# A change to a kernel

A Trainium2 kernel in raw Bass. Each change is traced through the code before it is run; then its result is given, and at the end why.

## The inputs

The reference program's inputs, by name, type and shape:

~~~text
x: float32 [16, 112, 512]
ctx_2048: float32 [16, 375, 512]
L0_attn_gamma: float32 [512]
L0_attn_beta: float32 [512]
L0_attn_W1: float32 [128, 512]
L0_attn_b1: float32 [128]
L0_attn_W2: float32 [64, 128]
L0_attn_b2: float32 [64]
L0_attn_W3: float32 [1, 64]
L0_attn_b3: float32 [1]
L0_attn_Wqkv: float32 [192, 512]
L0_attn_bqkv: float32 [192]
L0_attn_Wout: float32 [512, 64]
L0_attn_bout: float32 [512]
L0_xattn_Wq: float32 [512, 512]
L0_xattn_bq: float32 [512]
L0_xattn_Wkv: float32 [512, 1024]
L0_xattn_bkv: float32 [1024]
L0_xattn_Wp: float32 [512, 512]
L0_xattn_bp: float32 [512]
L0_ffn_w1: float32 [1408, 512]
L0_ffn_w2: float32 [1408, 512]
L0_ffn_w3: float32 [512, 1408]
~~~

## The kernel

This version passes the check below. Parts that the changes do not touch are left out, as marked.

~~~python
from contextlib import ExitStack
import numpy as np
import concourse.bass as bass
from concourse import mybir
ALU = mybir.AluOpType
ACT = mybir.ActivationFunctionType
F32 = mybir.dt.float32
BF16 = mybir.dt.bfloat16
FP16 = mybir.dt.float16
U16 = mybir.dt.uint16
X = mybir.AxisListType.X
ds = bass.ds
B, S, D = 16, 112, 512
ROWS = B * S
P = 128
RT = ROWS // P
DC = D // P
F1, F2 = 128, 64
SH, SD = 32, 2
SK = SH * SD
TOP = max(1, int(S * 0.1))
GI = 8
NG = S // GI
# ... lines 24 to 26 left out
KEYS = B * CTX
H, HD = 16, 32
KT = 125
NKT = KEYS // KT
NEXP = 3
MAGIC = 1.5 * 2.0 ** 23
FFN = 1408
MC = FFN // P
class Chain:
    def __init__(self, eng, sem, base=0):
        self.eng, self.sem, self.base, self.n = eng, sem, base, 0
    def link(self, ins, carrier=None):
        self.n += 1
        ins.then_inc(self.sem, 1)
        self.eng.wait_ge(self.sem, self.base + self.n)
        if carrier is not None:
            self.eng.memset(carrier, 0.0)
def rstd_newton(dve, chain, rstd, var, tmp):
    chain.link(dve.tensor_tensor(tmp, var, rstd, ALU.mult))
# ... lines 46 to 56 stand in the diff
        def pb(name, shape, dt=F32):
            return ctx.enter_context(nc.psum_tensor("p1_" + name, shape, dt))
        def sem(name):
            return ctx.enter_context(nc.semaphore("p1_" + name))
        xa = sb("xa", [S, B * D])
        w1 = sb("w1", [P, DC, F1])
        wqkv = sb("wqkv", [P, DC, 3 * SK])
        gamma, beta = sb("gamma", [P, DC]), sb("beta", [P, DC])
# ... lines 65 to 75 stand in the diff
        stats = sb("stats", [S, B * 6])
        mv = sb("mv", [S, B, 2])
        var, mean, rstd, tmp = (sb(n, [S, B]) for n in ("var", "mean", "rstd", "tmp"))
# ... lines 79 to 82 left out
        qkv = sb("qkv", [S, 2, 3 * SK])
# ... lines 84 to 91 stand in the diff
        wait_col = sb("wait_col", [S, 1])
        rest, rest2 = sb("rest", [S, S]), sb("rest2", [S, S])
        mask = sb("mask", [S, S], BF16)
# ... lines 95 to 100 left out
        ao = sb("ao", [S, P])
# ... lines 102 to 108 stand in the diff
        s_in = sem("s_in")
        s_w3z, s_w3g, s_aoz, s_stat, s_sqrt = sem("s_w3z"), sem("s_w3g"), sem("s_aoz"), sem("s_stat"), sem("s_sqrt")
        s_pc, s_prep, s_start = sem("s_pc"), sem("s_prep"), sem("s_start")
        s_xn, s_xT, s_xnT, s_hq, s_hb, s_hn, s_kvp = (sem(n) for n in ("s_xn", "s_xT", "s_xnT", "s_hq", "s_hb", "s_hn", "s_kvp"))
        s_pairv, s_paira, s_mm1, s_u, s_mm2 = (sem(n) for n in ("s_pairv", "s_paira", "s_mm1", "s_u", "s_mm2"))
# ... lines 114 to 121 stand in the diff
            (wqkv[:], a["WqkvT"].rearrange("(c p) f -> p c f", p=P)),
            (gamma[:], a["gamma"]),
            (beta[:], a["beta"]),
            (b1[:], a["b1"].rearrange("(p a) -> p a", a=1)),
# ... lines 126 to 134 stand in the diff
        def schedule(eng_steps, pair_step, last=None):
            for g in range(NG):
                pair_step(g)
                for at, step in eng_steps:
                    if at == g:
# ... lines 140 to 145 stand in the diff
                for half in range(2):
# ... lines 147 to 151 left out
        def _(sp):
            for out, src in loads:
                sp.dma_start(out, src).then_inc(s_in, 16)
            sp.wait_ge(s_w3z, 2)
# ... lines 156 to 166 stand in the diff
            dve.memset(w3g[:], 0.0).then_inc(s_w3z, 1)
            dve.sem_inc(s_mask, 1)
            dve.memset(ao[:], 0.0).then_inc(s_aoz, 1)
# ... lines 170 to 177 stand in the diff
            dve.wait_ge(s_stat, B)
            for b in range(B):
                dve.bn_aggr(mv[:, b, :], stats[:, 6 * b:6 * b + 6]).then_inc(s_stat, 1)
            dve.wait_ge(s_stat, 2 * B)
# ... lines 182 to 191 left out
            def project(b, par):
# ... lines 193 to 198 left out
                c.link(dve.tensor_tensor(kvr[:, 0, :], kv, kvp[:, par, 0, :], ALU.subtract))
                c.link(dve.tensor_copy(kvp[:, par, 1, :], kvr[:, 0, :]))
# ... lines 201 to 207 stand in the diff
                c.link(dve.max(best[:, 8:16], rest[:]))
                c.link(dve.memset(best[:, TOP:16], FLOOR), wait_col[:])
                c.link(dve.match_replace(rest2[:], best[:, 8:16], rest[:], FLOOR))
                dve.tensor_scalar(mask[:], rest2[:], FLOOR, None, ALU.is_equal).then_inc(s_mask, 1)
# ... lines 212 to 241 left out
            def run(b, par, post, prep):
# ... lines 243 to 253 left out
                else:
                    def pairs(g):
                        if g == 0:
                            dve.wait_ge(s_hn, b + 1)
# ... lines 258 to 264 stand in the diff
                    schedule(steps, pairs)
# ... lines 266 to 277 left out
        def _(act):
# ... lines 279 to 299 left out
            def run(b, par, post, prep):
# ... lines 301 to 305 left out
                if isinstance(b, int) and b == B:
                    for _, step in steps:
                        step()
                    return
# ... lines 310 to 316 stand in the diff
                def relus(g):
                    if g == 0:
                        act.wait_ge(s_hn, b + 1)
                        act.wait_ge(s_hb, b + 1)
                        for ahead in range(AHEAD):
                            pairs(ahead)
# ... lines 323 to 331 stand in the diff
            act.wait_ge(s_in, LOADED)
# ... lines 333 to 336 left out
        def _(pe):
# ... lines 338 to 346 left out
            def hqkv(b):
# ... lines 348 to 352 left out
                for c in range(DC):
                    ins = pe.matmul(ps_hq[0:S, 256:256 + 3 * SK], xnT[:, c, :], wqkv[:, c, :],
# ... lines 355 to 369 stand in the diff
            def gather(par, lo, signal):
# ... lines 371 to 386 left out
            def run(b, par, post, prep):
# ... lines 388 to 398 left out
                def layer2(g):
                    pe.wait_ge(s_pairv, NG * b + g + 1)
                    pe.wait_ge(s_paira, NG * b + g + 1)
                    if g >= 2 or not isinstance(b, int) or b > 0:
                        pe.wait_ge(s_u, NG * b + g - 1)
                    half = GI // 2 * S
                    for side in range(2):
# ... lines 406 to 417 stand in the diff
def layer_norm_rows(dve, c, y, stats, mv, mean, rstd, var, tmp, s_var, s_sqrt, sqrts):
# ... lines 419 to 422 left out
    dve.tensor_scalar(var[:], mv[:, :, 1], EPS, None, ALU.add).then_inc(s_var, 1)
    dve.wait_ge(s_var, sqrts)
# ... lines 425 to 431 stand in the diff
        def pb(name, shape, dt=F32):
# ... lines 433 to 442 stand in the diff
        qf, qn = sb("qf", [P, H, HD]), sb("qn", [P, H, HD])
        qi = sb("qi", [P, 2, D], BF16)
        am, rq = sb("am", [P, H]), sb("rq", [P, H])
# ... lines 446 to 467 stand in the diff
            sp.dma_start(qT_dram.rearrange("(c p) n -> p c n", p=P), qT[:]).then_inc(s["st"], 16)
# ... lines 469 to 475 stand in the diff
                    .then_inc(s["o"], 1)
            def queries(t):
                pe.wait_ge(s["tT"], t + 1)
# ... lines 479 to 501 left out
        def _(act):
            act.wait_ge(s["var"], 1)
            act.activation(tmp[:], var[:], ACT.Sqrt).then_inc(s["sqrt"], 1)
            for t in range(RT + 2):
# ... lines 506 to 509 left out
                if t >= 2:
                    u = t - 2
                    act.wait_ge(s["i"], u + 1)
                    act.activation(qT[:, :, u * P:(u + 1) * P], ps_i[:, u % 2, 0:D].rearrange("p (c n) -> p c n", c=DC),
                                   ACT.Copy).then_inc(s["qT"], 1)
# ... lines 515 to 521 stand in the diff
                dve.tensor_tensor(y[:, t, :], y[:, t, :], bout[:], ALU.add).then_inc(s["y"], 1)
# ... lines 523 to 529 left out
            for t in range(RT):
# ... lines 531 to 537 left out
                c.link(dve.tensor_scalar(rq[:], rq[:], SCALE, None, ALU.mult))
                c.link(dve.tensor_tensor(qn[:], qf[:], rq[:].unsqueeze(2).broadcast_to([P, H, HD]), ALU.mult))
# ... lines 540 to 546 stand in the diff
        def pb(name, shape, dt=F32):
            return ctx.enter_context(nc.psum_tensor("p3_" + name, shape, dt))
        def sem(name):
# ... lines 550 to 558 stand in the diff
        kd = sb("kd", [KT, R, D])
        kd2 = sb("kd2", [KT, 2, D])
        kd3 = sb("kd3", [KT, 2, D])
        part = sb("part", [KT, R, 3, D], BF16)
        kTs = sb("kTs", [P, 2, DC * 3, CH], BF16)
        vf = sb("vf", [KT, R, D])
# ... lines 565 to 580 stand in the diff
        LAG = 3
        def steps(eng, step):
# ... lines 583 to 593 left out
        def has(j, lag):
            return not (isinstance(j, int) and (j < lag or j - lag >= NKT))
# ... lines 596 to 603 stand in the diff
            def store_v(ch, half):
                for sub in range(2):
                    sp.wait_ge(s["vf"], 2 * ch + sub + 1)
# ... lines 607 to 634 left out
        def _(pool):
            def step(j, r):
                if has(j, 0):
                    pool.wait_ge(s["h"], j + 1)
                    later(pool, s["m"], j - 1)
                    later(pool, s["r3"], j - 1)
                    pool.tensor_tensor(kd2[:, r % 2, :], kd[:, r, :], part[:, r, 0, :], ALU.subtract)\
                        .then_inc(s["r2"], 1)
                if has(j, 1):
                    pool.wait_ge(s["m"], j)
                    pool.wait_ge(s["r2"], j)
                    later(pool, s["l"], j - 2)
                    pool.tensor_tensor(kd3[:, (r - 1) % 2, :], kd2[:, (r - 1) % 2, :], part[:, (r - 1) % R, 1, :],
                                       ALU.subtract).then_inc(s["r3"], 1)
            steps(pool, step)
            pool.wait_ge(s["vmax"], NKT)
# ... lines 651 to 657 stand in the diff
                    pe.wait_ge(s_ctx[half], 16 * (j // R + 1) if isinstance(j, int) else 16 * (quotient[0] + 1))
                    for w, (ps, done, used) in enumerate(((ps_k, s["k"], s["kf"]), (ps_v, s["v"], s["vf"]))):
                        later(pe, used, j - 1)
                        for c in range(DC):
                            ins = pe.matmul(ps[:, r % 2, :], ctxT[:, half, c, sub * KT:(sub + 1) * KT],
                                            wkv[:, c, w * D:(w + 1) * D], start=(c == 0), stop=(c == DC - 1))
                        ins.then_inc(done, 1)
                if has(j, LAG):
                    o = (r - LAG) % R
                    pe.wait_ge(s["l"], j - LAG + 1)
                    later(pe, s["ev"], j - LAG)
                    for c in range(DC):
                        for n in range(3):
                            ins = pe.transpose(ps_T[:, (c * 3 + n) // 8, (c * 3 + n) % 8, 0:KT],
                                               part[:, o, n, c * P:(c + 1) * P], identb[0:KT, 0:KT])
                    ins.then_inc(s["T"], 1)
# ... lines 674 to 683 left out
        def _(act):
            def step(j, r):
                if has(j, 0):
                    act.wait_ge(s["kd"], j + 1)
                    later(act, s["T"], j - R + 1)
                    act.activation(part[:, r, 0, :], kd[:, r, :], ACT.Copy).then_inc(s["h"], 1)
                if has(j, 1):
                    act.wait_ge(s["r2"], j)
                    act.activation(part[:, (r - 1) % R, 1, :], kd2[:, (r - 1) % 2, :], ACT.Copy).then_inc(s["m"], 1)
                if has(j, 2):
                    act.wait_ge(s["r3"], j - 1)
                    act.activation(part[:, (r - 2) % R, 2, :], kd3[:, (r - 2) % 2, :], ACT.Copy).then_inc(s["l"], 1)
                if has(j, LAG):
                    o = (r - LAG) % R
                    act.wait_ge(s["T"], j - LAG + 1)
                    if not (isinstance(j, int) and j - LAG < R):
                        if isinstance(j, int):
                            act.wait_ge(s_kst[o // 2], 16 * DC * ((j - LAG) // R))
                        else:
                            act.wait_ge(s_kst[o // 2], 16 * DC * (quotient[0] if r >= LAG else quotient[0] - 1))
                    for b, n in ((0, 8), (1, 4)):
                        ins = act.activation(kTs[:, o // 2, b * 8:b * 8 + n, (o % 2) * KT:(o % 2 + 1) * KT],
                                             ps_T[:, b, 0:n, 0:KT], ACT.Copy)
                    ins.then_inc(s["ev"], 1)
# ... lines 708 to 716 left out
            for j in range(NKT, NKT + LAG):
                step(j, j % R)
# ... lines 719 to 725 stand in the diff
                c = Chain(dve, s["chain"], LINKS * j)
                dve.wait_ge(s["k"], j + 1)
                dve.tensor_tensor(kf[:].rearrange("p h d -> p (h d)"), ps_k[:, r % 2, :], bk[:], ALU.add)\
                   .then_inc(s["kf"], 1)
# ... lines 730 to 732 left out
                dve.tensor_tensor(vf[:, r, :], ps_v[:, r % 2, :], bv[:], ALU.add).then_inc(s["vf"], 1)
# ... lines 734 to 741 left out
                dve.tensor_tensor(vmax[0:KT, :], vmax[0:KT, :], vf[:, r, :], ALU.max).then_inc(s["vmax"], 1)
# ... lines 743 to 753 left out
            c = Chain(dve, s["chain2"])
# ... lines 755 to 761 stand in the diff
        def pb(name, shape, dt=F32):
            return ctx.enter_context(nc.psum_tensor("p4_" + name, shape, dt))
        def sem(name):
            return ctx.enter_context(nc.semaphore("p4_" + name))
        SG = 6
        GW = KEYS // SG
        MW = GW // 2
        NB = 6
        TB = NKT // NB
# ... lines 771 to 775 left out
        vf, vn = sb("vf", [KT, NKT * HD]), sb("vn", [KT, NKT * HD])
        nsq = sb("nsq", [P, H * RT])
# ... lines 778 to 780 left out
        top = sb("top", [P, 2, SG])
        mx, bias = sb("mx", [P, 2]), sb("bias", [P, 2])
# ... lines 783 to 800 stand in the diff
                for part in range(3):
                    sp.dma_start(kT[part * HD:(part + 1) * HD, hp, :], kT_dram[part, ds(h * HD, HD), :])\
                      .then_inc(s_kq[hp], 16)
# ... lines 804 to 806 left out
                sp.sem_inc(s["free"], 1)
                sp.dma_start(vf[:].rearrange("p (j d) -> p j d", d=HD), vd[:, :, ds(h * HD, HD)]).then_inc(s["vf"], 16)
# ... lines 809 to 814 stand in the diff
        def is_first(n):
            return isinstance(n, int) and n == 0
        def heads(eng, first, step, finish):
            first()
# ... lines 819 to 827 stand in the diff
            with eng.Fori(0, H // 2 - 1) as k:
# ... lines 829 to 834 left out
        def _(pool):
# ... lines 836 to 844 left out
                pool.sem_inc(s["round"], 1)
                pool.tensor_scalar(vh[:, hp, :], vn[:], MAGIC, MAGIC, ALU.add, ALU.subtract).then_inc(s["vr"], 1)
            values(0, 0)
            values(1, 1)
            with pool.Fori(1, H // 2) as k:
                for hp in range(2):
                    values(2 * k + hp, hp)
# ... lines 852 to 858 stand in the diff
                later(pe, s["copy"], SG * n + g - 1)
# ... lines 860 to 863 left out
            def turn(n, i, t, hp, k):
# ... lines 865 to 877 left out
            def step(n, t, par, hp, k, last=False):
                if isinstance(t, int) and t == RT - 1:
                    nxt = (0, 1 - hp, k + hp)
                else:
                    nxt = (t + 1, hp, k)
                before = (t - 1, hp, k) if not (isinstance(t, int) and t == 0) else (RT - 1, 1 - hp, k + hp - 1)
                for g in range(SG):
                    if g == SG - 1 and isinstance(t, int) and t == 0:
                        pe.wait_ge(s["vr"], 2 * k + hp + 1)
                        later(pe, s["norm"], 2 * k + hp)
                    if not last:
                        products(n + 1, g, *nxt)
                    for lag, work in ((ATTEND, attend), (TURN, turn)):
                        if g >= lag:
                            work(n, g - lag, t, hp, k)
                        elif not is_first(n):
                            work(n - 1, g - lag + NB, *before)
# ... lines 895 to 905 left out
        def _(act):
            act.preload_act_table(ACT.Exp)
            act.wait_ge(s["nsq"], 1)
            def evac(n, i):
                act.wait_ge(s["T"], NB * n + i + 1)
                act.wait_ge(s["pv"], NB * n + i + 1)
                act.activation(et[:, i, :], ps_t[:, i % 2, :].bitcast(U16), ACT.Copy).then_inc(s["eva"], 1)
            def step(n, t, par, hp, k, last=False):
# ... lines 914 to 921 stand in the diff
                    if part == NEXP - 1:
                        evac(n, 1)
                    elif not is_first(n):
                        evac(n - 1, 2 * part + 3)
# ... lines 926 to 930 left out
        def _(dve):
            dve.tensor_scalar(nsq[:], sq[:].rearrange("p h t -> p (h t)"), -1.0, None, ALU.mult).then_inc(s["nsq"], 1)
# ... lines 933 to 942 left out
                dve.tensor_reduce(mx[:, par:par + 1], top[:, par, :], X, ALU.max).then_inc(s["top"], 1)
# ... lines 944 to 949 left out
                dve.tensor_copy(et[:, i, :], ps_t[:, i % 2, :].bitcast(U16)).then_inc(s["evd"], 1)
# ... lines 951 to 960 left out
            def step(n, t, par, hp, k, last=False):
                for g in range(SG):
                    if g >= COPY and (g - COPY) % 2 == 0:
                        evac(n, g - COPY)
                    if g < COPY and (g - COPY) % 2 == 0 and not is_first(n):
                        evac(n - 1, g - COPY + NB)
                    if not last:
                        copies(n + 1, g, 1 - par)
                if not last:
                    biases(n + 1, 1 - par)
                if isinstance(t, int) and t == 0 and not is_first(n):
                    normalise(2 * k + hp - 1, 1 - hp)
# ... lines 973 to 979 left out
                normalise(H - 1, 1)
# ... lines 981 to 987 stand in the diff
        def pb(name, shape, dt=F32):
# ... lines 989 to 1015 stand in the diff
            for i in range(3):
                pool.wait_ge(s["mass"], i + 1)
                pool.partition_all_reduce(total[:, i:i + 1], mass[:, i:i + 1], P, bass.bass_isa.ReduceOp.add)\
# ... lines 1019 to 1025 stand in the diff
                    for c in range(DC):
                        ins = pe.transpose(ps_t[:, t % 2, c, :], xo[:, t, c * P:(c + 1) * P], ident[:])
# ... lines 1028 to 1036 left out
            for t in range(RT):
# ... lines 1038 to 1042 left out
                ins.then_inc(s["xt"], 1)
# ... lines 1044 to 1050 stand in the diff
            act.wait_ge(s["var"], 1)
            act.activation(tmp[:], var[:], ACT.Sqrt).then_inc(s["sqrt"], 1)
            for t in range(RT + 1):
# ... lines 1054 to 1056 left out
                if t >= 1:
                    u = t - 1
                    act.wait_ge(s["xr"], u + 1)
                    act.activation(xl[:, :, u * P:(u + 1) * P], rest[:, u % 2, :, :], ACT.Copy, scale=1.0 / LOW)\
                       .then_inc(s["xl"], 1)
# ... lines 1062 to 1087 stand in the diff
                dve.wait_ge(s["y"], t + 1)
# ... lines 1089 to 1094 left out
            for t in range(RT):
                dve.wait_ge(s["xh"], t + 1)
# ... lines 1097 to 1103 stand in the diff
    with ExitStack() as ctx:
        def sb(name, shape, dt=F32):
            return ctx.enter_context(nc.sbuf_tensor("p6_" + name, shape, dt))
        def pb(name, shape, dt=F32):
            return ctx.enter_context(nc.psum_tensor("p6_" + name, shape, dt))
# ... lines 1109 to 1115 stand in the diff
        s = {n: sem("s_" + n) for n in "u sig hid hh rest hl o y var sqrt n out chain".split()}
# ... lines 1117 to 1236 left out
def decoder(nc, a, out):
    x1_dram = nc.dram_tensor("x1_rows", (ROWS, D), F32, kind="Internal").ap()
    qT_dram = nc.dram_tensor("q_ints_T", (D, ROWS), BF16, kind="Internal").ap()
    kT_dram = nc.dram_tensor("k_parts_T", (3, D, KEYS), BF16, kind="Internal").ap()
    v_dram = nc.dram_tensor("v_rows", (KEYS, D), F32, kind="Internal").ap()
    with ExitStack() as ctx:
# ... lines 1243 to 1259 stand in the diff
    import concourse.bacc as _bacc
# ... lines 1261 to 1265 left out
    at = _np.arange(S)
# ... lines 1267 to 1287 left out
~~~

## The check

Each version is built for the chip and then run in the instruction-level simulator with its race detector on. The run must end, and the outputs must be finite and agree with the reference within bounds. A version can fail by a data race, a semaphore race, a deadlock, NaN or inf, wrong values, a read of memory that it has not written, or a refusal by the build. The simulator fills memory that was never written with NaN and refuses most reads of bytes that still belong to an earlier tile. The race detector takes semaphore waits and drains, with what follows from them, as order. Queue order serves between TensorE's matmuls and transposes, except in the row-tile case below; on another engine it does not order a compute instruction's write after an earlier compute instruction's read, whatever the distance. It also counts as data races, when nothing orders them, two engines on one PSUM bank and 32-partition quadrant, reads included; two matmuls from different row tiles of one tiling mode into one bank and quadrant; and two Pool instructions in which different Q7 cores both read or both write the same 16 partitions, the cores being counted from each operand's start partition. A wait on an engine's compute instruction covers its earlier compute instructions. Most reads of SBUF or PSUM bytes last written under another tensor's name are refused, padding included.

## Change 1, to the kernel above

~~~diff
--- before.py
+++ after.py
@@ -46,11 +46,12 @@
     chain.link(dve.tensor_tensor(tmp, tmp, rstd, ALU.mult))
     chain.link(dve.tensor_scalar(tmp, tmp, -0.5, 1.5, ALU.mult, ALU.add))
     chain.link(dve.tensor_tensor(rstd, rstd, tmp, ALU.mult))
-def sparse_attention(nc, a, aoT):
+def sparse_attention(nc, a, aoT, ident, identb, ahead):
     POSTL = 18
     PREPL = 5
     RING = NG // 2
-    SIDES = 2 * NG
+    QUAD = 32
+    HALF = S // 2
     with ExitStack() as ctx:
         def sb(name, shape, dt=F32):
             return ctx.enter_context(nc.sbuf_tensor("p1_" + name, shape, dt))
@@ -65,11 +66,9 @@
         b1, b2 = sb("b1", [P, 1]), sb("b2", [P, 1])
         w2 = sb("w2", [F1, F2])
         w3 = sb("w3", [P, 2])
-        w3g = sb("w3g", [P, NG * (SIDES + 2)])
-        b3 = sb("b3", [SIDES, 1])
+        w3g = sb("w3g", [P, RING * (QUAD + 2)])
+        b3 = sb("b3", [2 * QUAD, 1])
         bqkv = sb("bqkv", [S, 3 * SK])
-        ident = sb("ident", [P, P])
-        identb = sb("identb", [S, S], BF16)
         tri = sb("tri", [S, S], BF16)
         offdiag = sb("offdiag", [S, S])
         rank = sb("rank", [S, TOP, S], BF16)
@@ -84,8 +83,8 @@
         kvp = sb("kvp", [S, 2, 3, 2 * SK], BF16)
         kvr = sb("kvr", [S, 2, 2 * SK])
         pair = sb("pair", [F1, RING, GI * S])
-        u = sb("u", [P, 2, GI // 2 * S])
-        sims = sb("sims", [SIDES, GI // 2 * S])
+        u = sb("u", [P, RING, GI // 2 * S])
+        sims = sb("sims", [2 * QUAD, GI // 2 * S])
         simr = sb("simr", [S, S])
         sim = sb("sim", [S, S])
         best = sb("best", [S, 16])
@@ -102,7 +101,7 @@
         ps_xT = pb("ps_xT", [P, DC, P])
         ps_hq = pb("ps_hq", [P, 512])
         ps_u = pb("ps_u", [P, 2, 512])
-        ps_sim = pb("ps_sim", [SIDES, 512])
+        ps_sim = pb("ps_sim", [2 * QUAD, 512])
         ps_one = pb("ps_one", [P, 512])
         ps_g = pb("ps_g", [S, 2, 512])
         NH1 = 512 // SK
@@ -114,8 +113,8 @@
         s_sims, s_sim, s_mask, s_mT, s_mTs, s_cum, s_oh = (sem(n) for n in ("s_sims", "s_sim", "s_mask", "s_mT", "s_mTs", "s_cum", "s_oh"))
         s_gk, s_sc, s_ex, s_gv, s_ao, s_aoT, s_aoTs = (sem(n) for n in ("s_gk", "s_sc", "s_ex", "s_gv", "s_ao", "s_aoT", "s_aoTs"))
         AHEAD = 2
-        V, T, A = (3, 5, 7, 10, 11, 0, 13), (3, 5, 7, 9, 11, 0, 3), (9, 12, 2, 4)
-        DV = 7
+        V, T, A = (4, 6, 8, 11, 13, 0, 13), (3, 5, 6, 9, 13, 0, 2), (9, 13, 1, 5)
+        DV = 5
         loads = [
             (xa[:].rearrange("s (b d) -> s b d", b=B), a["x"].rearrange("b s d -> s b d")),
             (w1[:], a["W1T"].rearrange("(c p) f -> p c f", p=P)),
@@ -126,9 +125,9 @@
             (b2[0:F2], a["b2"].rearrange("(p a) -> p a", a=1)),
             (b2[F2:P], a["b2"].rearrange("(p a) -> p a", a=1)),
             (w2[:], a["W2T"]),
-            (b3[:], a["b3"].rearrange("(p a) -> p a", a=1).broadcast_to([SIDES, 1])),
+            (b3[:], a["b3"].rearrange("(p a) -> p a", a=1).broadcast_to([2 * QUAD, 1])),
             (bqkv[:], a["bqkv"].rearrange("(p a) -> p a", p=1).broadcast_to([S, 3 * SK])),
-            (ident[:], a["ident"]), (identb[:], a["identb"][0:S, 0:S]), (tri[:], a["tri"]),
+            (ident[:], a["ident"]), (identb[:], a["identb"]), (tri[:], a["tri"]),
             (offdiag[:], a["offdiag"]), (rank[:], a["rank"]),
         ]
         LOADED = 16 * len(loads) + 32
@@ -140,6 +139,8 @@
                         step()
             if last:
                 last()
+        def row(g, r):
+            return HALF * (g % 2) + GI * (g // 2) + r
         def batches(eng, run):
             run(0, 0, post=False, prep=True)
             with eng.Fori(0, (B - 2) // 2) as k:
@@ -156,11 +157,15 @@
             w3col = a["W3"].rearrange("a f -> f a")
             sp.dma_start(w3[0:F2, 0:1], w3col).then_inc(s_in, 16)
             sp.dma_start(w3[F2:P, 1:2], w3col).then_inc(s_in, 16)
+            for inputs in ahead:
+                fetch(sp, inputs)
             with sp.Fori(0, B) as b:
                 sp.wait_ge(s_sims, b + 1)
                 sp.wait_ge(s_mask, b + 1)
-                sp.dma_start(simr[:], sims[:].rearrange("m (r j) -> m r j", j=S)).then_inc(s_sim, 16)
-            sp.wait_ge(s_sim, 16 * B)
+                for odd in range(2):
+                    sp.dma_start(simr[odd * HALF:(odd + 1) * HALF, :],
+                                 sims[odd * QUAD:odd * QUAD + NG, :].rearrange("m (r j) -> m r j", j=S)).then_inc(s_sim, 16)
+            sp.wait_ge(s_sim, 32 * B)
         @block.vector
         def _(dve):
             dve.memset(w3[:], 0.0).then_inc(s_w3z, 1)
@@ -170,8 +175,8 @@
             dve.wait_ge(s_in, LOADED)
             dve.wait_ge(s_aoz, 1)
             dve.wait_ge(s_w3z, 2)
-            dve.tensor_copy(w3g[:].rearrange("p (g c) -> p g c", g=NG)[:, :, 0:2],
-                            w3[:].unsqueeze(1).broadcast_to([P, NG, 2])).then_inc(s_w3g, 1)
+            dve.tensor_copy(w3g[:].rearrange("p (m c) -> p m c", m=RING)[:, :, 0:2],
+                            w3[:].unsqueeze(1).broadcast_to([P, RING, 2])).then_inc(s_w3g, 1)
             start = Chain(dve, s_start)
             with dve.Fori(0, B) as b:
                 dve.bn_stats(stats[:, ds(b * 6, 6)], xa[:, ds(b * D, D)]).then_inc(s_stat, 1)
@@ -201,7 +206,7 @@
                 c.link(dve.tensor_tensor(kvr[:, 1, :], kvr[:, 0, :], kvp[:, par, 1, :], ALU.subtract))
                 dve.tensor_copy(kvp[:, par, 2, :], kvr[:, 1, :]).then_inc(s_kvp, 1)
             def topk(b, c):
-                dve.wait_ge(s_sim, 16 * (b + 1))
+                dve.wait_ge(s_sim, 32 * (b + 1))
                 c.link(dve.tensor_tensor(sim[:], simr[:], offdiag[:], ALU.mult), wait_col[:])
                 c.link(dve.max(best[:, 0:8], sim[:]), wait_col[:])
                 c.link(dve.match_replace(rest[:], best[:, 0:8], sim[:], FLOOR), wait_col[:])
@@ -258,7 +263,7 @@
                             dve.wait_ge(s_hb, b + 1)
                         later(dve, s_mm1, NG * b + g - RING + 1)
                         for r in range(DV):
-                            i = GI * g + r
+                            i = row(g, r)
                             ins = dve.tensor_scalar(pair[:, g % RING, r * S:(r + 1) * S], hn[:, par, :],
                                                     hb[:, par, i:i + 1], 0.0, ALU.add, ALU.max)
                         ins.then_inc(s_pairv, 1)
@@ -310,7 +315,7 @@
                 def pairs(g):
                     later(act, s_mm1, NG * b + g - RING + 1)
                     for r in range(DV, GI):
-                        i = GI * g + r
+                        i = row(g, r)
                         ins = act.activation(pair[:, g % RING, r * S:(r + 1) * S], hn[:, par, :], ACT.Relu,
                                              bias=hb[:, par, i:i + 1])
                     ins.then_inc(s_paira, 1)
@@ -323,9 +328,8 @@
                     if g + AHEAD < NG:
                         pairs(g + AHEAD)
                     act.wait_ge(s_mm1, NG * b + g + 1)
-                    if g >= 2 or not isinstance(b, int) or b > 0:
-                        act.wait_ge(s_mm2, NG * b + g - 1)
-                    act.activation(u[:, g % 2, :], ps_u[:, g % 2, 0:GI // 2 * S], ACT.Relu,
+                    later(act, s_mm2, NG * b + g - RING + 1)
+                    act.activation(u[:, g % RING, :], ps_u[:, g % 2, 0:GI // 2 * S], ACT.Relu,
                                    bias=b2[:, 0:1]).then_inc(s_u, 1)
                 schedule(steps, relus)
             act.sem_inc(s_aoTs, 1)
@@ -355,15 +359,17 @@
                                     start=(c == 0), stop=(c == DC - 1))
                 ins.then_inc(s_hq, 1)
             def layer3(b, g):
-                pe.wait_ge(s_u, NG * b + g + 1)
+                if g % 2 == 0:
+                    pe.wait_ge(s_u, NG * b + g + 2)
                 if g == 0 and (not isinstance(b, int) or b > 0):
                     pe.wait_ge(s_sims, b)
-                pe.matmul(ps_sim[:, 0:GI // 2 * S], w3g[:, g * SIDES:(g + 1) * SIDES], u[:, g % 2, :],
-                          start=(g == 0), stop=(g == NG - 1)).then_inc(s_mm2, 1)
+                at = g % 2 * QUAD
+                pe.matmul(ps_sim[at:at + QUAD, 0:GI // 2 * S], w3g[:, g // 2 * QUAD:(g // 2 + 1) * QUAD],
+                          u[:, g % RING, :], start=(g < 2), stop=(g >= NG - 2)).then_inc(s_mm2, 1)
             def mask_back(b):
                 pe.wait_ge(s_mask, b + 2)
                 pe.wait_ge(s_aoTs, b + 1)
-                pe.transpose(ps_one[:].bitcast(BF16)[0:S, 0:S], mask[:], identb[:]).then_inc(s_mT, 1)
+                pe.transpose(ps_one[:].bitcast(BF16)[0:S, 0:S], mask[:], identb[0:S, 0:S]).then_inc(s_mT, 1)
             def count(b):
                 pe.wait_ge(s_mTs, b + 1)
                 pe.matmul(ps_one[0:S, 0:S], tri[:], maskT[:], start=True, stop=True).then_inc(s_cum, 1)
@@ -406,12 +412,20 @@
                         ins = pe.matmul(ps_u[side * F2:(side + 1) * F2, g % 2, 0:half], w2[:],
                                         pair[:, g % RING, side * half:(side + 1) * half], start=True, stop=True)
                     ins.then_inc(s_mm1, 1)
-                    if g >= 1:
-                        layer3(b, g - 1)
-                schedule(steps, layer2, last=lambda: layer3(b, NG - 1))
+                    if g >= 2 and g % 2 == 0:
+                        layer3_pair(g - 2)
+                def layer3_pair(g):
+                    layer3(b, g)
+                    layer3(b, g + 1)
+                schedule(steps, layer2, last=lambda: layer3_pair(NG - 2))
             transpose_x(0)
             hqkv(0)
             batches(pe, run)
+def fetch(sp, inputs):
+    for out, src in inputs[1]:
+        sp.dma_start(out, src).then_inc(inputs[2], 16)
+def row_of(vector, rows):
+    return vector.rearrange("(o n) -> o n", o=1).broadcast_to([rows, vector.shape[0]])
 def later(eng, sem, value):
     if not isinstance(value, int) or value > 0:
         eng.wait_ge(sem, value)
@@ -425,7 +439,15 @@
     dve.wait_ge(s_sqrt, sqrts)
     c.link(dve.reciprocal(rstd[:], tmp[:]))
     rstd_newton(dve, c, rstd[:], var[:], tmp[:])
-def project_queries(nc, a, aoT, sq, x1_dram, qT_dram):
+def query_inputs(nc, ctx, a):
+    y, wout, wq, bout, bq = (ctx.enter_context(nc.sbuf_tensor("p2_" + n, shape, F32)) for n, shape in (
+        ("y", [P, RT, D]), ("wout", [SK, D]), ("wq", [P, DC, D]), ("bout", [P, D]), ("bq", [P, D])))
+    return (y, wout, wq, bout, bq), [
+        (y[:], a["x"].rearrange("b s d -> (b s) d").rearrange("(t p) d -> p t d", p=P)),
+        (wout[:], a["WoutT"]), (wq[:], a["Wq"].rearrange("(c p) n -> p c n", p=P)),
+        (bout[:], row_of(a["bout"], P)), (bq[:], row_of(a["bq"], P)),
+    ], ctx.enter_context(nc.semaphore("p2_s_in"))
+def project_queries(nc, a, inputs, aoT, sq, ident, identb, x1_dram, qT_dram):
     with ExitStack() as ctx:
         def sb(name, shape, dt=F32):
             return ctx.enter_context(nc.sbuf_tensor("p2_" + name, shape, dt))
@@ -433,10 +455,7 @@
             return ctx.enter_context(nc.psum_tensor("p2_" + name, shape, dt))
         def sem(name):
             return ctx.enter_context(nc.semaphore("p2_" + name))
-        y = sb("y", [P, RT, D])
-        wout, wq = sb("wout", [SK, D]), sb("wq", [P, DC, D])
-        bout, bq = sb("bout", [P, D]), sb("bq", [P, D])
-        ident, identb = sb("ident", [P, P]), sb("identb", [P, P], BF16)
+        (y, wout, wq, bout, bq), loads, s_in = inputs
         stats, mv = sb("stats", [P, RT, 6]), sb("mv", [P, RT, 2])
         mean, rstd, var, tmp = (sb(n, [P, RT]) for n in ("mean", "rstd", "var", "tmp"))
         yT = sb("yT", [P, 2, DC, P])
@@ -446,22 +465,13 @@
         qT = sb("qT", [P, DC, ROWS], BF16)
         ps_o, ps_t, ps_q = pb("ps_o", [P, 2, D]), pb("ps_t", [P, 2, DC, P]), pb("ps_q", [P, 2, D])
         ps_i = pb("ps_i", [P, 2, 2 * D], BF16)
-        names = "in o y var sqrt x1 c t tT q qi i qT st"
+        names = "o y var sqrt x1 c t tT q qi i qT st"
         s = {n: sem("s_" + n) for n in names.split()}
-        loads = [
-            (y[:], a["x"].rearrange("b s d -> (b s) d").rearrange("(t p) d -> p t d", p=P)),
-            (wout[:], a["WoutT"]), (wq[:], a["Wq"].rearrange("(c p) n -> p c n", p=P)),
-            (bout[:], a["bout"].rearrange("(o n) -> o n", o=1).broadcast_to([P, D])),
-            (bq[:], a["bq"].rearrange("(o n) -> o n", o=1).broadcast_to([P, D])),
-            (ident[:], a["ident"]), (identb[:], a["identb"]),
-        ]
         LOADED = 16 * len(loads)
         SCALE = float(1.0 / np.sqrt(HD))
         block = ctx.enter_context(nc.Block())
         @block.sync
         def _(sp):
-            for out, src in loads:
-                sp.dma_start(out, src).then_inc(s["in"], 16)
             sp.wait_ge(s["x1"], RT)
             sp.dma_start(x1_dram.rearrange("(t p) d -> p t d", p=P), y[:]).then_inc(s["st"], 16)
             sp.wait_ge(s["qT"], RT)
@@ -469,7 +479,7 @@
             sp.wait_ge(s["st"], 32)
         @block.tensor
         def _(pe):
-            pe.wait_ge(s["in"], LOADED)
+            pe.wait_ge(s_in, LOADED)
             for t in range(RT):
                 later(pe, s["y"], t - 1)
                 pe.matmul(ps_o[:, t % 2, :], aoT[:, t * P:(t + 1) * P], wout[:], start=True, stop=True)\
@@ -515,7 +525,7 @@
         @block.vector
         def _(dve):
             c = Chain(dve, sem("s_chain"))
-            dve.wait_ge(s["in"], LOADED)
+            dve.wait_ge(s_in, LOADED)
             for t in range(RT):
                 dve.wait_ge(s["o"], t + 1)
                 c.link(dve.scalar_tensor_tensor(y[:, t, :], y[:, t, :], 2.0, ps_o[:, t % 2, :], ALU.mult, ALU.add))
@@ -540,7 +550,14 @@
                 later(dve, s["i"], t - 1)
                 dve.tensor_scalar(qi[:, t % 2, :], qn[:].rearrange("p h d -> p (h d)"), MAGIC, MAGIC,
                                   ALU.add, ALU.subtract).then_inc(s["qi"], 1)
-def project_keys(nc, a, svr, rv, kT_dram, v_dram):
+def key_inputs(nc, ctx, a):
+    wkv, bk, bv = (ctx.enter_context(nc.sbuf_tensor("p3_" + n, shape, F32)) for n, shape in (
+        ("wkv", [P, DC, 2 * D]), ("bk", [KT, D]), ("bv", [KT, D])))
+    return (wkv, bk, bv), [
+        (wkv[:], a["Wkv"].rearrange("(c p) n -> p c n", p=P)),
+        (bk[:], row_of(a["bkv"][0:D], KT)), (bv[:], row_of(a["bkv"][D:2 * D], KT)),
+    ], ctx.enter_context(nc.semaphore("p3_s_in"))
+def project_keys(nc, a, inputs, svr, rv, identb, kT_dram, v_dram):
     with ExitStack() as ctx:
         def sb(name, shape, dt=F32):
             return ctx.enter_context(nc.sbuf_tensor("p3_" + name, shape, dt))
@@ -550,9 +567,7 @@
             return ctx.enter_context(nc.semaphore("p3_" + name))
         R = 4
         CH = 2 * KT
-        wkv = sb("wkv", [P, DC, 2 * D])
-        bk, bv = sb("bk", [KT, D]), sb("bv", [KT, D])
-        identb = sb("identb", [P, P], BF16)
+        (wkv, bk, bv), loads, s_in = inputs
         ctxT = sb("ctxT", [P, 2, DC, CH])
         kf, kn = sb("kf", [KT, H, HD]), sb("kn", [KT, H, HD])
         am, sk, rk = sb("am", [KT, H]), sb("sk", [KT, H]), sb("rk", [KT, H])
@@ -565,16 +580,10 @@
         vmax, vall = sb("vmax", [P, D]), sb("vall", [P, D])
         ps_k, ps_v = pb("ps_k", [KT, 2, D]), pb("ps_v", [KT, 2, D])
         ps_T = pb("ps_T", [P, 2, 16, P], BF16)
-        s = {n: sem("s_" + n) for n in ("in ctx k v kf vf kd h m l r2 r3 T ev kst chain vmax vmz vr chain2").split()}
+        s = {n: sem("s_" + n) for n in ("ctx k v kf vf kd h m l r2 r3 T ev kst chain vmax vmz vr chain2").split()}
         s_ctx = [s["ctx"], sem("s_ctx1")]
         s_kst = [s["kst"], sem("s_kst1")]
         s_vst = [sem(f"s_vst_{i}") for i in range(R)]
-        loads = [
-            (wkv[:], a["Wkv"].rearrange("(c p) n -> p c n", p=P)),
-            (bk[:], a["bkv"][0:D].rearrange("(o n) -> o n", o=1).broadcast_to([KT, D])),
-            (bv[:], a["bkv"][D:2 * D].rearrange("(o n) -> o n", o=1).broadcast_to([KT, D])),
-            (identb[:], a["identb"]),
-        ]
         LOADED = 16 * len(loads)
         NCH = NKT // 2
         ctxT_d = a["ctxT"].rearrange("(c p) n -> p c n", p=P)
@@ -596,8 +605,6 @@
         block = ctx.enter_context(nc.Block())
         @block.sync
         def _(sp):
-            for out, src in loads:
-                sp.dma_start(out, src).then_inc(s["in"], 16)
             def load(ch, half):
                 later(sp, s["v"], 2 * (ch - 1))
                 sp.dma_start(ctxT[:, half, :, :], ctxT_d[:, :, ds(ch * CH, CH)]).then_inc(s_ctx[half], 16)
@@ -651,7 +658,7 @@
             pool.partition_all_reduce(vall[:], vmax[:], P, bass.bass_isa.ReduceOp.max).then_inc(s["vr"], 1)
         @block.tensor
         def _(pe):
-            pe.wait_ge(s["in"], LOADED)
+            pe.wait_ge(s_in, LOADED)
             def step(j, r):
                 if has(j, 0):
                     half, sub = r // 2, r % 2
@@ -719,7 +726,7 @@
         @block.vector
         def _(dve):
             dve.memset(vmax[:], 0.0).then_inc(s["vmz"], 1)
-            dve.wait_ge(s["in"], LOADED)
+            dve.wait_ge(s_in, LOADED)
             dve.wait_ge(s["vmz"], 1)
             LINKS = 6
             def tile(j, r):
@@ -755,7 +762,7 @@
             dve.wait_ge(s["vr"], 1)
             c.link(dve.tensor_scalar(svr[:], vall[:], 1.0 / 127.0, 1e-8, ALU.mult, ALU.max))
             c.link(dve.reciprocal(rv[:], svr[:]))
-def cross_attention(nc, a, sq, svr, rv, xo, qT_dram, kT_dram, v_dram):
+def cross_attention(nc, sq, svr, rv, xo, identb, ahead, qT_dram, kT_dram, v_dram):
     with ExitStack() as ctx:
         def sb(name, shape, dt=F32):
             return ctx.enter_context(nc.sbuf_tensor("p4_" + name, shape, dt))
@@ -783,18 +790,17 @@
         sums = sb("sums", [P, 2, RT * NEXP])
         den, rden = sb("den", [P, RT]), sb("rden", [P, RT])
         on = sb("on", [P, RT, HD])
-        identb = sb("identb", [P, P], BF16)
         ps_s = pb("ps_s", [P, 2, 2, 512])
         ps_t = pb("ps_t", [KT, 2, TB * P], BF16)
         ps_o = pb("ps_o", [P, 2, 512])
-        s = {n: sem("s_" + n) for n in "id turn nsq qk copy top bias exp T evd eva pv chain norm vf vn vr free round".split()}
+        s = {n: sem("s_" + n) for n in "nsq qk copy top bias exp T evd eva pv chain norm vf vn vr free round".split()}
         s_kq = [sem("s_kq0"), sem("s_kq1")]
         ND = 6
+        FEW = 4
         TURN, COPY, ATTEND = 3, 4, 6
         block = ctx.enter_context(nc.Block())
         @block.sync
         def _(sp):
-            sp.dma_start(identb[:], a["identb"]).then_inc(s["id"], 16)
             def load(h, hp):
                 if not isinstance(h, int) or h >= 2:
                     sp.wait_ge(s["qk"], SG * RT * (h - 1))
@@ -809,6 +815,7 @@
             vd = v_dram.rearrange("(j p) d -> p j d", p=KT)
             load(0, 0)
             load(1, 1)
+            fetch(sp, ahead)
             with sp.Fori(1, H // 2) as k:
                 for hp in range(2):
                     load(2 * k + hp, hp)
@@ -819,9 +826,9 @@
             step(0, 0, 0, 0, 0)
             def head(k, hp, last):
                 base = RT * (2 * k + hp)
-                with eng.Fori(0, (RT - 2) // 2) as m:
-                    for half in range(2):
-                        step(base + 2 * m + 1 + half, 2 * m + 1 + half, 1 - half, hp, k)
+                with eng.Fori(0, (RT - 2) // FEW) as m:
+                    for i in range(FEW):
+                        step(base + FEW * m + 1 + i, FEW * m + 1 + i, (1 + i) % 2, hp, k)
                 step(base + RT - 1, RT - 1, 1, hp, k, last=last)
                 if not last:
                     step(base + RT, 0, 0, 1 - hp, k + hp)
@@ -852,7 +859,6 @@
         @block.tensor
         def _(pe):
             pe.sem_inc(s["pv"], NB)
-            pe.wait_ge(s["id"], 16)
             def products(n, g, t, hp, k):
                 if g == 0 and isinstance(t, int) and t == 0:
                     pe.wait_ge(s_kq[hp], 16 * ND * (k + 1))
@@ -914,8 +920,7 @@
                 for part in range(NEXP):
                     if part == 0:
                         act.wait_ge(s["bias"], n + 1)
-                    later(act, s["T"], NB * (n - 1) + (part + 1) * NB // NEXP)
-                    act.sem_inc(s["turn"], 1)
+                        act.sem_inc(s["free"], 1)
                     act.activation(e[:, part * EP:(part + 1) * EP], sc[:, par, part * EP:(part + 1) * EP], ACT.Exp,
                                    bias=bias[:, par:par + 1], scale=sq[:].rearrange("p h t -> p (h t)")[:, ds(n, 1)],
                                    accum_out=sums[:, hp, ds(t * NEXP + part, 1)]).then_inc(s["exp"], 1)
@@ -981,7 +986,16 @@
             dve.memset(den[:], 1.0).then_inc(s["norm"], 1)
             heads(dve, first, step, finish)
 LOW = 2.0 ** -12
-def output_projection(nc, a, xo, y, t1, t2, t3, xh, xl, x1_dram):
+def weight_sources(a):
+    return [a[n].rearrange("(c p) n -> p c n", p=P) for n in ("w1T", "w2T", "w3T")]
+def projection_inputs(nc, ctx, a):
+    wp, bp, raw = (ctx.enter_context(nc.sbuf_tensor("p5_" + n, shape, F32)) for n, shape in (
+        ("wp", [P, DC, D]), ("bp", [P, D]), ("raw", [P, DC * FFN])))
+    return (wp, bp, raw), [
+        (wp[:], a["Wp"].rearrange("(c p) n -> p c n", p=P)), (bp[:], row_of(a["bp"], P)),
+        (raw[:].rearrange("p (c n) -> p c n", c=DC), weight_sources(a)[0]),
+    ], ctx.enter_context(nc.semaphore("p5_s_in"))
+def output_projection(nc, a, inputs, ident, xo, y, t1, t2, t3, xh, xl, x1_dram):
     with ExitStack() as ctx:
         def sb(name, shape, dt=F32):
             return ctx.enter_context(nc.sbuf_tensor("p5_" + name, shape, dt))
@@ -989,27 +1003,21 @@
             return ctx.enter_context(nc.psum_tensor("p5_" + name, shape, dt))
         def sem(name):
             return ctx.enter_context(nc.semaphore("p5_" + name))
-        wp, bp = sb("wp", [P, DC, D]), sb("bp", [P, D])
-        ident = sb("ident", [P, P])
-        raw = sb("raw", [P, DC * FFN])
+        (wp, bp, raw), loads, s_in = inputs
         mass, total, thr = sb("mass", [P, 3]), sb("total", [P, 3]), sb("thr", [P, 2, 3])
         stats, mv = sb("stats", [P, RT, 6]), sb("mv", [P, RT, 2])
         mean, rstd, var, tmp = (sb(n, [P, RT]) for n in ("mean", "rstd", "var", "tmp"))
         yT = sb("yT", [P, 2, DC, P])
         rest = sb("rest", [P, 2, DC, P])
         ps_t, ps_o = pb("ps_t", [P, 2, DC, P]), pb("ps_o", [P, 2, D])
-        s = {n: sem("s_" + n) for n in "in raw x t tT o y var sqrt n xt xh xr xl mass total tern chain".split()}
-        WD = [a["w1T"].rearrange("(c p) n -> p c n", p=P), a["w2T"].rearrange("(c p) n -> p c n", p=P),
-              a["w3T"].rearrange("(c p) n -> p c n", p=P)]
+        s = {n: sem("s_" + n) for n in "raw x t tT o y var sqrt n xt xh xr xl mass total tern low chain".split()}
         block = ctx.enter_context(nc.Block())
         @block.sync
         def _(sp):
-            sp.dma_start(wp[:], a["Wp"].rearrange("(c p) n -> p c n", p=P)).then_inc(s["in"], 16)
-            sp.dma_start(bp[:], a["bp"].rearrange("(o n) -> o n", o=1).broadcast_to([P, D])).then_inc(s["in"], 16)
-            sp.dma_start(ident[:], a["ident"]).then_inc(s["in"], 16)
             sp.dma_start(y[:], x1_dram.rearrange("(t p) d -> p t d", p=P)).then_inc(s["x"], 16)
-            for i, w in enumerate(WD):
-                later(sp, s["tern"], i)
+            for i in (1, 2):
+                w = weight_sources(a)[i]
+                later(sp, s["tern"], i - 1)
                 sp.dma_start(raw[:].rearrange("p (c n) -> p c n", c=w.shape[1]), w).then_inc(s["raw"], 16)
         @block.gpsimd
         def _(pool):
@@ -1019,7 +1027,7 @@
                     .then_inc(s["total"], 1)
         @block.tensor
         def _(pe):
-            pe.wait_ge(s["in"], 48)
+            pe.wait_ge(s_in, 16 * len(loads))
             for t in range(RT + 1):
                 if t < RT:
                     later(pe, s["tT"], t - 1)
@@ -1044,7 +1052,22 @@
         @block.scalar
         def _(act):
             act.preload_act_table(ACT.Sqrt)
+            def weigh(i):
+                if i == 0:
+                    act.wait_ge(s_in, 16 * len(loads))
+                else:
+                    act.wait_ge(s["raw"], 16 * i)
+                act.activation((t1, t2, t3)[i][:, 0, :], raw[:], ACT.Abs, accum_out=mass[:, i:i + 1]).then_inc(s["mass"], 1)
+            def low(i):
+                act.wait_ge(s["tern"], i + 1)
+                t = (t1, t2, t3)[i]
+                act.activation(t[:, 1, :], t[:, 0, :], ACT.Copy, scale=LOW).then_inc(s["low"], 1)
+            weigh(0)
             for t in range(RT):
+                if t in (4, 7):
+                    weigh(t // 3)
+                if t in (5, 8, 12):
+                    low(t // 4 - 1)
                 act.wait_ge(s["t"], t + 1)
                 later(act, s["o"], t - 1)
                 act.activation(yT[:, t % 2, :, :], ps_t[:, t % 2, :, :], ACT.Copy).then_inc(s["tT"], 1)
@@ -1062,26 +1085,19 @@
         @block.vector
         def _(dve):
             c = Chain(dve, s["chain"])
-            def weigh(i):
-                dve.wait_ge(s["raw"], 16 * (i + 1))
-                dve.tensor_reduce(mass[:, i:i + 1], raw[:], X, ALU.add, apply_absolute_value=True)\
-                   .then_inc(s["mass"], 1)
             def ternary(i):
                 dve.wait_ge(s["total"], i + 1)
                 c.link(dve.tensor_scalar(thr[:, 0, i:i + 1], total[:, i:i + 1], 0.5 / (D * FFN), 0.5e-8, ALU.mult, ALU.add))
                 c.link(dve.tensor_scalar(thr[:, 1, i:i + 1], thr[:, 0, i:i + 1], -1.0, None, ALU.mult))
                 hi, lo = (t1, t2, t3)[i][:, 0, :], (t1, t2, t3)[i][:, 1, :]
                 c.link(dve.tensor_scalar(lo, raw[:], thr[:, 1, i:i + 1], None, ALU.is_lt))
-                c.link(dve.scalar_tensor_tensor(hi, raw[:], thr[:, 0, i:i + 1], lo, ALU.is_gt, ALU.subtract))
-                dve.tensor_scalar(lo, hi, LOW, None, ALU.mult).then_inc(s["tern"], 1)
-            weigh(0)
-            dve.wait_ge(s["in"], 48)
+                dve.scalar_tensor_tensor(hi, raw[:], thr[:, 0, i:i + 1], lo, ALU.is_gt, ALU.subtract)\
+                   .then_inc(s["tern"], 1)
+            dve.wait_ge(s_in, 16 * len(loads))
             dve.wait_ge(s["x"], 16)
             for t in range(RT):
-                if t in (3, 7, 11):
+                if t in (2, 5, 9):
                     ternary(t // 4)
-                if t in (5, 9):
-                    weigh(t // 4)
                 dve.wait_ge(s["o"], t + 1)
                 c.link(dve.tensor_tensor(y[:, t, :], y[:, t, :], ps_o[:, t % 2, :], ALU.add))
                 dve.tensor_tensor(y[:, t, :], y[:, t, :], bp[:], ALU.add).then_inc(s["y"], 1)
@@ -1097,7 +1113,7 @@
                 later(dve, s["xl"], t - 1)
                 dve.tensor_tensor(rest[:, t % 2, :, :], ps_t[:, t % 2, :, :], xh[:, :, t * P:(t + 1) * P], ALU.subtract)\
                    .then_inc(s["xr"], 1)
-def feed_forward(nc, y, t1, t2, t3, xh, xl, out):
+def feed_forward(nc, room, y, t1, t2, t3, xh, xl, out):
     CT = 2
     CR = CT * P
     NC = RT // CT
@@ -1109,7 +1125,8 @@
         def sem(name):
             return ctx.enter_context(nc.semaphore("p6_" + name))
         sig, hid, rest = sb("sig", [P, 2, CR]), sb("hid", [P, 2, CR]), sb("rest", [P, 2, CR])
-        hh, hl = sb("hh", [P, 2, MC, CR], FP16), sb("hl", [P, 2, MC, CR], FP16)
+        parts = room[:].bitcast(FP16).rearrange("p (part h m r) -> p part h m r", part=2, h=2, m=MC)
+        hh, hl = parts[:, 0], parts[:, 1]
         stats, mv = sb("stats", [P, RT * 6]), sb("mv", [P, RT, 2])
         mean, rstd, var, tmp = (sb(n, [P, RT]) for n in ("mean", "rstd", "var", "tmp"))
         ps_1, ps_2, ps_o = pb("ps_1", [P, 2, 512]), pb("ps_2", [P, 2, 512]), pb("ps_o", [P, 2, D])
@@ -1243,17 +1260,23 @@
         def sb(name, shape, dt=F32):
             return ctx.enter_context(nc.sbuf_tensor(name, shape, dt))
         sq, svr, rv = sb("q_scales", [P, H, RT]), sb("v_scales", [P, D]), sb("v_scale_inverses", [P, D])
-        with nc.sbuf_tensor("aoT", [SK, ROWS], F32) as aoT:
-            sparse_attention(nc, a, aoT)
-            project_queries(nc, a, aoT, sq, x1_dram, qT_dram)
-        project_keys(nc, a, svr, rv, kT_dram, v_dram)
+        ident, identb = sb("ident", [P, P]), sb("identb", [P, P], BF16)
+        with ExitStack() as for_keys:
+            of_keys = key_inputs(nc, for_keys, a)
+            with ExitStack() as for_queries:
+                of_queries = query_inputs(nc, for_queries, a)
+                aoT = for_queries.enter_context(nc.sbuf_tensor("aoT", [SK, ROWS], F32))
+                sparse_attention(nc, a, aoT, ident, identb, (of_queries, of_keys))
+                project_queries(nc, a, of_queries, aoT, sq, ident, identb, x1_dram, qT_dram)
+            project_keys(nc, a, of_keys, svr, rv, identb, kT_dram, v_dram)
         xo = sb("xo", [P, RT, D])
-        cross_attention(nc, a, sq, svr, rv, xo, qT_dram, kT_dram, v_dram)
+        of_projection = projection_inputs(nc, ctx, a)
+        cross_attention(nc, sq, svr, rv, xo, identb, of_projection, qT_dram, kT_dram, v_dram)
         y = sb("y", [P, RT, D])
         t1, t2, t3 = (sb(n, [P, 2, DC * FFN], BF16) for n in ("t1", "t2", "t3"))
         xh, xl = sb("xh", [P, DC, ROWS], FP16), sb("xl", [P, DC, ROWS], FP16)
-        output_projection(nc, a, xo, y, t1, t2, t3, xh, xl, x1_dram)
-        feed_forward(nc, y, t1, t2, t3, xh, xl, out)
+        output_projection(nc, a, of_projection, ident, xo, y, t1, t2, t3, xh, xl, x1_dram)
+        feed_forward(nc, of_projection[0][2], y, t1, t2, t3, xh, xl, out)
 def kernel(**inputs):
     import numpy as _np
     import ml_dtypes as _ml
~~~

### Trace

1. Hunks in order.
 - Phase 1: `w3g`, `b3`, `sims`, `ps_sim` are resized (2 × 32 rows). `u` goes from 2 to `RING` slots. `ident`/`identb` become parameters.
 - `V, T, A, DV` are retuned, and `row(g, r)` is added.
 - SP fetches the phase 2 and 3 inputs early, and `simr` arrives by two DMAs, so `s_sim` counts 32 per batch.
 - `layer3` goes in pairs, with a new `at` quadrant.
 - `query_inputs` and `key_inputs` move allocations, loads and `s_in` out of phases 2 and 3.
 - Phase 4: `id` and `turn` go, an ACT wait on `s["T"]` goes, the loop is unrolled by `FEW`, and `fetch(sp, ahead)` is added.
 - Phase 5: `raw` is filled for weight 0 in phase 4; SP loads only weights 1 and 2. `weigh` moves to ACT, and `low` is new there.
 - Phase 6: `hh`, `hl` are views of `raw`.
 - The driver nests the new contexts.

2. Row mapping. In `w3g`, block m has W3 at columns 34m and 34m+1. The slice `g // 2 * QUAD` begins at 32m, so W3 sits at rows 2m and 2m+1. For m=0 that is 0,1; for m=3, 6,7; for m=6, 12,13, so 14 = `NG` rows per quadrant. Block m-1 ends below the slice and block m+1 begins at 34m+34, above it. A `sims` row holds 4×112 values, so `simr` row = 56·odd + 4(2m+side) + r, which is `HALF * (g % 2) + GI * (g // 2) + r`. The mapping agrees on DVE and ACT.

3. Do the two groups in the one `ps_sim` bank spoil each other? `at` is 0 or 32, so they lie in different quadrants, and the Trainium skill (PSUM) states that groups in different quadrants of one bank are independent. `start=(g < 2)` opens each quadrant once. K is 128 for both, hence no different row tiles.

4. `u` ring. ACT at g waits `s_mm2` ≥ 14b+g-6, which is layer 3 of g-7, the previous user of slot g%7. For g=0 in batch 1 this is 8, met by layer 3 of group 7 in batch 0. 14 is twice 7, so slots line up between batches. PE at even g waits `NG * b + g + 2`, covering both u(g) and u(g+1). Could this circle? layer3_pair(g-2) follows layer2(g), and needs u(g-1), which needs only layer2(g-1) and free slots from much earlier. No cycle appears there. The step lists for `V, T, A` are left out, so their new positions cannot be traced.

5. `s_sim`: batch b's two DMAs bring 32. Batch b+1's are issued after `s_mask` ≥ b+2, hence after topk(b), which waited for 32(b+1). No mixture. The lines that rewrite `sims` are left out; whether they wait on `s_sim` cannot be seen.

6. Early inputs. `y`, `wout`, `wq`, `wkv` and the biases are allocated before phase 1 and keep their names; consumers wait `s_in` with `LOADED = 16 * len(loads)`. `ident` and `identb` are loaded whole in phase 1 under `s_in`, `LOADED`. The phase 1 space total cannot be formed.

7. Phase 4: does dropping `later(act, s["T"], ...)` let `exp` overwrite `e` before PE has transposed it? Part p needs T ≥ 6(n-1)+2(p+1). Before part 1, `evac(n - 1, 3)` has waited for 6(n-1)+4. Before part 2, `evac(n - 1, 5)` waited for 6(n-1)+6. Before part 0, `evac(n-1, 1)`, at the end of the previous step, waited for 6(n-1)+2. The removed wait was implied. `FEW`: 12/4 = 3 trips, t = 1..12, and parity `(1 + i) % 2` matches n.

8. Phase 5, who writes `raw`? Weight 0 comes by `fetch`, signalled on `s_in`. ACT reads it in `weigh(0)` after `s_in` ≥ 48; DVE reads it twice in `ternary(0)`, at t=2, ending in `s["tern"]` = 1. Next writer: `for i in (1, 2)` with `later(sp, s["tern"], i - 1)`. For i=1 the value is 0, and `later` says `if not isinstance(value, int) or value > 0`, so nothing is waited for. The old loop used `i`, so that weight 1 waited for `tern` ≥ 1.

9. Does anything else hold SP back? The only SP instruction before it in this block is the `y` load, which has no wait and touches other bytes. So the DMA of weight 1 into `raw` is issued at the start of phase 5, unordered with `weigh(0)` and `ternary(0)`. A phase boundary cannot help: those readers are in the same block as the DMA.

10. For i=2 the wait is `tern` ≥ 1, so weight 2 overwrites `raw` before `ternary(1)`. Nothing makes DMA 2 follow DMA 1's completion either, and both add to `s["raw"]`, so `wait_ge(s["raw"], 16)` could be met by a mixture. These are second faults of the same slip.

11. The rest of phase 5: `weigh` writes t[:, 0], then DVE rewrites it after `total`, which follows `mass`. `low(i)` rewrites t[:, 1] after `tern` ≥ i+1, when its reader is done. `Abs` accumulates into an fp32 column; the Trainium skill says abs appears in every set, so Sqrt's preload serves.

12. Phase 6: `raw` is 4·1408·4 = 22528 bytes; `parts` is 2·2·11·256·2 = 22528, an exact fit. Phase 5 total: small globals 5760, `xo` 28672, inputs 32768, `y` 28672, t's 67584, xh/xl 28672, working tiles about 8900: near 201000, below about 212,800.

13. Weighing. The certain fault is step 8: a DMA write to `raw` that no semaphore orders after the ACT and DVE reads of weight 0. It holds on every schedule, and the race detector should report it at the start of phase 5. The mixed increments on `s["raw"]` and the wrong ternary weights come after it. A refusal or a stall in phase 1 from unseen lines is possible but has no printed support. The forecast is a data race.

Verdict before the run: it fails with a data race (chance of passing: 4 in 100).

### Result

The version failed with a data race.

~~~text
RaceCondition: Single-core race (core 0)
WRITE(p5_raw) without proper synchronization with prior op READ(p5_raw) which is Activation instruction #2639, but this WRITE is only synchronized with Activation instructions through #2638. The current op is SDMA packets on HWDGE queue of SP (qSPDynamicHW) engines 0,1,2,3,4,5,6,7,8,9,10,11,12,13,14,15 (#344 on engine 0).
Prior Instruction I-10820 : ACT Activation wait:S[p5_s_in]>=48 out=[dt.bfloat16@t1_set:[[11264, 128], [1, 5632]], dt.float32@p5_mass_set:[[3, 128], [1, 1]]] in=[dt.float32@p5_raw_set:[[5632, 128], [1, 5632]], 0, 1, 0] func=ActivationFunctionType.Abs  update:S[p5_s_mass]++1
Current Instruction I-10556 :  SP DMACopy out=[dt.float32@p5_raw_set:[[5632, 128], [1408, 4], [1, 1408]]] in=[dt.float32@in_w2T_set:[[1408, 128], [180224, 4], [1, 1408]]] queue=qSPDynamicHW mode=Copy oob_is_err=True cce_op=AluOpType.bypass single_packet=False ant_dge_precooked=True  update:S[p5_s_raw]+=16
~~~

## Trying a fix

Step 8 found it: I-10556, the `w2T` DMA into `p5_raw`, is unordered with I-10820, the `Abs` read in `weigh(0)`, since `i - 1` is 0. Each reload needs `tern` at i; that also cures step 10's faults. Waiting on `mass` alone would leave `ternary` reading `raw`.

~~~diff
--- before.py
+++ after.py
@@ -1018,5 +1018,5 @@
             for i in (1, 2):
                 w = weight_sources(a)[i]
-                later(sp, s["tern"], i - 1)
+                later(sp, s["tern"], i)
                 sp.dma_start(raw[:].rearrange("p (c n) -> p c n", c=w.shape[1]), w).then_inc(s["raw"], 16)
         @block.gpsimd
~~~

`tern` at i follows both DVE reads of weight i-1, and through `total` and `mass` the ACT read. The second DMA then also follows `weigh(1)`, so `raw` cannot mix. No circle appears: ACT wants weight 1 at t=4 and DVE frees `raw` at t=2; likewise t=7 against t=5. `low` waits behind ternaries at t=2, 5 and 9. The remaining risk is a fault in phase 6 or wrong values, which the race hid. Chance of passing: 88 in 100.

The patched version passed the check.

The run confirms that `tern` at i orders both reloads of `raw`; on a chip the patched version was not run. The patch cures the fault: it restores the wait that the earlier loop had and keeps the early fetch of weight 0. It gives up only the overlap of a reload with reads of the old weight, which a single `raw` cannot safely offer. No other printed place needs mending.

## Why change 1 failed

`later` waits only `if not isinstance(value, int) or value > 0`, so a first value of 0 leaves the write with no wait for the readers of weight 0 in its own block. Before the change the loop also loaded weight 0, and its i made weight 1 wait for `tern` ≥ 1.

A chip would likely be harmed (not run): the Trainium skill's architecture page says that the engines run in parallel and synchronise only through semaphores, and no wait separates these accesses.

The trace in hindsight. The forecast was right. Step 8 decided it, by evaluating `later` with 0, and step 9 closed the exits. Two statements are false. Step 1 has `w3g` "resized (2 × 32 rows)", but it keeps P = 128 rows and goes from 14·30 = 420 to 7·34 = 238 columns; nothing rested on it. Step 2 says that block m-1 ends below the slice, but that block runs to column 34m-1, and for m ≥ 1 the slice begins at 32m, inside it. Its W3 columns, 34m-34 and 34m-33, lie below the slice, and the rest of the block is zero, so the mapping stands. Step 10's second fault is real in the printed lines and absent from the patched version: there DMA 2 waits for `tern` ≥ 2, which follows `mass` ≥ 2 through `total`, and so `weigh(1)`, which waits for `raw` ≥ 16. Steps 4 and 5 stopped at left-out lines (the step lists, the writer of `sims`); the patched version, which differs only in one SP line, settles those for the simulator.

To carry over. When the first load of a reused buffer moves to an earlier phase, recount the wait value of each remaining load against the reader it must follow, and check whether a helper such as `later` drops the wait at 0.
